# A change to a kernel

A Trainium2 kernel in raw Bass. Each change is traced through the code before it is run; then its result is given, and at the end why.

## The inputs

From the reference program:

~~~python
kernel_name = 'mk_adaln_d1_jaxref_r4_b06c38'
~~~

The reference program's inputs, by name, type and shape:

~~~text
L0_attn_x: float32 [1, 2048, 512]
L0_attn_w_qkv: float32 [512, 1536]
L0_attn_b_qkv: float32 [1536]
L0_attn_w_out: float32 [512, 512]
L0_attn_b_out: float32 [512]
L0_ffn_gate_up_packed: int32 [2816, 64]
L0_ffn_gate_up_scales: float16 [4, 2816]
L0_ffn_down_packed: int32 [512, 176]
L0_ffn_down_scales: float16 [11, 512]
L0_c: float32 [1, 512]
L0_wmod: float32 [512, 3072]
~~~

## The kernel

This version passes the check below. Parts that the changes do not touch are left out, as marked.

~~~python
from contextlib import ExitStack
import concourse.bass as bass
from concourse import mybir
P = 128
S, D, H = 2048, 512, 16
HD = D // H
KT = D // P
C = 512
TC = C // P
NC = S // C
ST = S // P
HG = P // HD
NG = H // HG
NI = 1408
IT = NI // P
GU = 2 * NI
WG = 16
NIB = 8
DN = IT * D // NG
# ... lines 20 to 24 left out
DOWN_SCALE = 2.0 ** 14
SA, CA, GA, SB, CB, GB = range(6)
F32, F32R = mybir.dt.float32, mybir.dt.float32r
F16, BF16, I32 = mybir.dt.float16, mybir.dt.bfloat16, mybir.dt.int32
# ... lines 29 to 31 left out
def attention_and_feed_forward(nc, io, keep):
# ... lines 33 to 36 left out
    PW = PC // PIECES
# ... lines 38 to 41 left out
    START = {(g, c): ROUND.index((g, c, 0)) for g in range(NG) for c in range(NC)}
# ... lines 43 to 51 left out
        first, end = (0, START[0, 3] - 3) if g == 0 else (START[g - 1, 3] - 2, START[g, 3] - 2)
# ... lines 53 to 84 left out
    def bank_width(c, t, b):
        return (t + 1) * P if b == c else C
# ... lines 87 to 101 stand in the diff
    QS = 4
    with ExitStack() as ctx:
        def sb(name, offset, shape, dt=F32):
            return nc.alloc_sbuf_tensor_at(name, shape, dt, offset=HOME + offset)
        def sem(name):
            return ctx.enter_context(nc.semaphore(name))
        q_st = [sb("q_st0", 0, [P, HG, S], F16), sb("q_st1", 69632, [P, HG, S], F16)]
        k_st = [sb("k_st0", 187008, [P, HG, S], F16), sb("k_st1", 86016, [P, HG, S], F16)]
        v_g = [sb("v_g0", 16384, [P, ST, P]), sb("v_g1", 102400, [P, ST, P])]
        w_gu_all = sb("w_gu", 24576, [P, KT * GU], F16)
        w_dn_all = sb("w_dn", 47104, [P, IT * D], F32R)
# ... lines 113 to 121 left out
        gate_rows = sb("gate_rows", 203392, [P, 2, D])
# ... lines 123 to 134 left out
        rstd = sb("rstd_c", 210784, [P, 2, TC])
        sq = sb("sq", 210816, [P, TC])
        rms = sb("rms", 210848, [P, 2, TC])
        folded = sb("folded", -64, [P, C // HD])
        wo_hi = sb("wo_hi", 0, [P, KT, D], F32R)
# ... lines 140 to 150 stand in the diff
        h1 = sb("h1", 108544, [P, 2, C])
        h1_hi = sb("h1_hi", 112640, [P, HB, C], F32R)
        h1_lo = sb("h1_lo", 118784, [P, HB, C], F32R)
        squares = sb("squares", 124928, [P, D])
# ... lines 155 to 176 left out
        w_gu = w_gu_all[:, :].rearrange("p (k n) -> p k n", k=KT)
        w_dn = w_dn_all[:, :].rearrange("p (t o) -> p t o", t=IT)
        sc_gu = sc[:, :].rearrange("p (o k) -> p o k", k=KT)
# ... lines 180 to 189 left out
        acc_ps = [acc0, acc1, acc2, acc3]
# ... lines 191 to 196 left out
        qkv_silu_done = sem("silu_done")
# ... lines 198 to 276 left out
        lo_loaded = [sem(f"lo_loaded{n}") for n in range(len(LO_PARTS))]
        consts_c = sem("consts_c")
# ... lines 279 to 287 stand in the diff
        bias_added = sem("bias_added")
# ... lines 289 to 292 left out
        sd_done = sem("sd_done_c")
        rstd_done = sem("rstd_done_c")
        xn_done = sem("xn_done_c")
        tp_done = sem("tp_done_c")
        ht_done = sem("ht_done_c")
        h_hi_done = sem("h_hi_done_c")
        h_lo_done = sem("h_lo_done_c")
        a_ready = sem("a_ready")
        a_read = sem("a_read")
        d_ready = sem("d_ready")
        d_read = sem("d_read")
        silu_done = sem("silu_done_c")
        h1_done = sem("h1_done")
# ... lines 306 to 313 stand in the diff
        normed = sem("normed")
        out_ready = sem("out_ready")
        last_row_out = sem("last_row_out")
        last_h1_done = sem("last_h1_done")
        last_h1_lo_done = sem("last_h1_lo_done")
# ... lines 319 to 334 stand in the diff
            sp.dma_start(shift[:, :], io["shifts"]).then_inc(shift_loaded, 16)
            def projections():
                for started in (*qk_out, *v_out):
                    sp.sem_inc(started, 1)
                def load_first(i):
                    cols = slice(i * C, (i + 1) * C)
# ... lines 341 to 354 left out
                def load_x(i):
                    sp.dma_start(qkv_xs[:, :, :], io["x"][bass.ds(i * C, C), :]
                                 .rearrange("(t p) d -> p t d", p=P)).then_inc(qkv_x_loaded, 16)
# ... lines 358 to 396 left out
            def spread(n):
# ... lines 398 to 401 left out
                sp.dma_start(recip[:, :],
# ... lines 403 to 432 stand in the diff
                    sp.dma_start(wo_stage[:, :, :], io["w_out"].rearrange("k p d -> p k d")).then_inc(wo_loaded, 16)
                    load_x(0)
                if at == Y0_AT:
                    sp.wait_ge(wo_split, 3 * KT)
                    sp.wait_ge(y_out[0], 8 * LAST * NC + 16)
                    load_y(0)
                for (g, c), start in START.items():
                    if at == start + STEPS[c] + FOLD:
                        fold(g * NC + c)
# ... lines 442 to 455 stand in the diff
            for started in (h1_done, h1_lo_done):
                pool.sem_inc(started, 1)
            pool.sem_inc(down_lo_done, 1)
# ... lines 459 to 462 left out
            def values(n):
                return code[:, n % 2, :].bitcast(F16).rearrange("p (w h) -> p w h", h=2)[:, :, 1]
            def down_count(n):
                return n // (2 * PIECES) * (2 * DOWN_PIECES) + n % (2 * PIECES)
            def unpack(n):
                g, p = PIECE_ORDER[n]
                pool.wait_ge(masked, n + 1)
                nc.gpsimd.tensor_tensor(w_gu_all[:, g * GU + p * PW:g * GU + (p + 1) * PW], values(n),
                                        full_scale[:, :].to_broadcast([P, PW]), ALU.mult).then_inc(decoded, 1)
            def unpack_down(n):
# ... lines 473 to 481 left out
                high = w_dn_all[:, at:at + PW]
# ... lines 483 to 499 left out
            def send(n):
                pool.wait_ge(y_done, n + 2)
                g, c = divmod(n, NC)
                pool.dma_start(io["y_cols"][g * P:(g + 1) * P, c * C:(c + 1) * C], y[:, c % 2, :])\
                    .then_inc(y_out[n % 2], 16)
            def gate_out_weights(k):
# ... lines 506 to 508 left out
                nc.gpsimd.tensor_tensor(wo_stage[:, k, :], wo_stage[:, k, :], gate_rows[:, 0, :], ALU.mult)\
                  .then_inc(wo_split, 1)
                pool.wait_ge(wo_split, 3 * k + 1)
                nc.gpsimd.tensor_copy(wo_hi[:, k, :], wo_stage[:, k, :]).then_inc(wo_split, 1)
# ... lines 513 to 550 stand in the diff
                nc.gpsimd.memset(qkv_eps[:, :], EPS).then_inc(const_done, 1)
# ... lines 552 to 573 left out
            for at in range(len(ROUND)):
                for (g, c), start in START.items():
                    if at == start + STEPS[c] + SEND:
                        send(g * NC + c)
# ... lines 578 to 583 left out
                        unpack(n)
# ... lines 585 to 601 stand in the diff
            act.sem_inc(y_copied, 1)
            act.sem_inc(sums_copied, 1)
            act.sem_inc(a_read, 1)
            entry = [0]
            def rows(g, c):
                act.wait_ge(sc_ready, entry[0] + 1)
                for j in range(HG):
                    nc.scalar.copy(q_st[g % 2][ROWM:ROWM + 1, j, c * C:(c + 1) * C],
# ... lines 610 to 619 left out
            def copy_out(g, c):
# ... lines 621 to 624 left out
                nc.scalar.copy(y[:, c % 2, :], y_ps[:, :]).then_inc(y_copied, 1)
                if n:
                    act.wait_ge(sums_out, 16 * n)
                nc.scalar.copy(sums_sb[:, :], sum_ps[:, :]).then_inc(sums_copied, 1)
            def deviation(i):
                act.wait_ge(mv_done, i * TC + TC)
                nc.scalar.activation(rstd[:, 0, :], mv[:, :, 1], ACT.Sqrt, bias=eps[:, 0:1]).then_inc(sd_done, 1)
            def modulate(i, f):
                act.wait_ge(tp_done, i * KT + f + 1)
# ... lines 634 to 702 stand in the diff
                if n == 6:
# ... lines 704 to 711 left out
            def projections():
                act.sem_inc(qk_evac, 2)
                act.sem_inc(qkv_ht_done, 1)
# ... lines 715 to 723 left out
                nc.scalar.activation(c_row[:, :], c_row[:, :], ACT.Silu).then_inc(qkv_silu_done, 1)
                nc.scalar.preload_act_table(ACT.Sqrt)
                def deviation(i):
                    act.wait_ge(qkv_mv_done, i * TC + TC)
                    nc.scalar.activation(qkv_rstd[:, 0, :], qkv_mv[:, :, 1], ACT.Sqrt, bias=qkv_eps[:, :]).then_inc(qkv_sd_done, 1)
                def modulate(i, tiles=range(KT)):
                    for f in tiles:
                        act.wait_ge(qkv_tp_done, i * KT + f + 2)
                        act.wait_ge(qkv_h_lo_done, i * KT + 1)
                        nc.scalar.activation(qkv_ht[:, f, :], tp[f][:, :], ACT.Identity, bias=mods[:, SA, f:f + 1],
                                             scale=mods[:, CA, f:f + 1]).then_inc(qkv_ht_done, 1)
# ... lines 735 to 747 left out
                def chunk(i, more):
                    for n in range(QK):
# ... lines 750 to 756 left out
                        nc.scalar.activation(qf[:, n % 2, :], qk_ps[n % 2][:, :], ACT.Identity,
                                             bias=bias_qk[:, n:n + 1],
                                             scale=HD ** -0.5 if n < KT else 1.0).then_inc(qk_evac, 1)
# ... lines 760 to 782 left out
            deviation(0)
            copy_out(LAST, NC - 1)
# ... lines 785 to 794 stand in the diff
                nc.scalar.activation(squares[:, :], acc_ps[t][:, :], ACT.Square,
                                     accum_out=sq[:, t:t + 1]).then_inc(rows_squared, 1)
                act.wait_ge(rows_squared, (NC - 1) * TC + t + 1)
                nc.scalar.activation(rms[:, 0, t:t + 1], sq[:, t:t + 1], ACT.Sqrt, bias=eps[:, 1:2],
                                     scale=DOWN_SCALE ** 2 / D).then_inc(rms_done, 1)
        @block.vector
        def _(dve):
            nc.vector.memset(ones[:, :], 1.0).then_inc(consts, 1)
            dve.sem_inc(mx_free, MX0 + XR)
            for started in (y_done, x1_done):
                dve.sem_inc(started, 1)
            dve.sem_inc(decoded, 2)
            dve.sem_inc(d_read, DB)
# ... lines 808 to 832 left out
            def invert_sums(n):
                dve.wait_ge(folded_loaded, 16 * (n + 1))
                nc.vector.reciprocal(folded[:, :], folded[:, :]).then_inc(recip_done, 1)
            def scale_heads(n):
                dve.wait_ge(recip_loaded, 16 * (n + 1))
                dve.wait_ge(y_copied, n + 2)
                nc.vector.tensor_tensor(y[:, n % NC % 2, :], y[:, n % NC % 2, :], recip[:, :], ALU.mult).then_inc(y_done, 1)
# ... lines 840 to 847 left out
            def split_y(i, t):
                if t == 0:
                    dve.wait_ge(y_loaded, i * 16 + 16)
                dve.wait_ge(prod_ready, i * TC + max(0, t - 1) + 1)
                cols = slice(t * P, (t + 1) * P)
                nc.vector.tensor_copy(y_hi[:, t % 2, :, :], xy[:, :, cols]).then_inc(y_hi_done, 1)
                dve.wait_ge(y_hi_done, i * TC + t + 1)
                nc.vector.tensor_tensor(y_lo[:, t % 2, :, :], xy[:, :, cols], y_hi[:, t % 2, :, :].bitcast(F32),
                                        ALU.subtract).then_inc(y_lo_done, 1)
            def residual(i, t):
                dve.wait_ge(prod_ready, i * TC + t + 2)
                dve.wait_ge(bias_added, i * TC + t + 1)
                nc.vector.tensor_tensor(row_tile(i, t), row_tile(i, t), front_bank(i, t)[:, :], ALU.add)\
                  .then_inc(x1_done, 1)
            def statistics(i, t):
                dve.wait_ge(x1_done, i * TC + t + 2)
                dve.sem_inc(rows_seen, 1)
                nc.vector.bn_stats(stats[:, t, :], row_tile(i, t)).then_inc(stats_done, 1)
# ... lines 866 to 916 stand in the diff
                for t in range(TC):
# ... lines 918 to 960 stand in the diff
                dve.sem_inc(qk_lo_done, 1)
                def statistics(i, t):
                    if i == 0:
                        dve.wait_ge(x0_loaded[t], 16)
                    elif t == 0:
                        dve.wait_ge(qkv_x_loaded, i * 16)
                    nc.vector.bn_stats(qkv_stats[:, t, :], qkv_xs[:, t, :]).then_inc(qkv_stats_done, 1)
                    dve.wait_ge(qkv_stats_done, i * TC + t + 1)
                    dve.sem_inc(stats_seen, 1)
                    nc.vector.bn_aggr(qkv_mv[:, t, :], qkv_stats[:, t, :]).then_inc(qkv_mv_done, 1)
                def normalize(i):
                    dve.wait_ge(qkv_sd_done, i + 1)
                    nc.vector.reciprocal(qkv_rstd[:, 1, :], qkv_rstd[:, 0, :]).then_inc(qkv_rstd_done, 1)
                    dve.wait_ge(qkv_rstd_done, i + 1)
                    dve.wait_ge(qkv_tp_done, i * KT + 1)
                    for t in range(TC):
                        nc.vector.tensor_scalar(qkv_xn[:, t, :], qkv_xs[:, t, :], qkv_mv[:, t, 0:1], qkv_rstd[:, 1, t:t + 1],
                                                ALU.subtract, ALU.mult).then_inc(qkv_xn_done, 1)
                def split_h(i, tiles=range(KT)):
                    if i > 1:
                        dve.wait_ge(qk_ready, (i - 1) * QK + 1)
                        dve.wait_ge(v_ready, (i - 1) * TC + 1)
                    for f in tiles:
                        dve.wait_ge(qkv_ht_done, i * KT + f + 2)
                        nc.vector.tensor_copy(qkv_h_hi[:, i % 2, f, :], qkv_ht[:, f, :]).then_inc(qkv_h_hi_done, 1)
                        dve.wait_ge(qkv_h_hi_done, i * KT + f + 1)
                        nc.vector.tensor_tensor(qkv_h_lo[:, i % 2, f, :], qkv_ht[:, f, :], qkv_h_hi[:, i % 2, f, :].bitcast(F32),
                                                ALU.subtract).then_inc(qkv_h_lo_done, 1)
# ... lines 989 to 1068 left out
            for at in range(len(ROUND)):
# ... lines 1070 to 1074 left out
                for part in range(KT):
                    a, b = len(todo) * part // KT, len(todo) * (part + 1) // KT
                    maxima(todo[a:b])
                    for (g, c), start in START.items():
                        if at == start + STEPS[c] + TURN and part == 0:
                            invert_sums(g * NC + c)
                        if at == start + STEPS[c] + SCALE and part == 0:
                            scale_heads(g * NC + c)
                    for n in PIECES_AT[at] if part % 2 == 0 else []:
                        decode(n, part // 2)
                if at in FRONT_AT:
                    t = FRONT_AT[at]
                    if t + 2 < TC:
# ... lines 1088 to 1100 stand in the diff
        def _(pe):
            pe.sem_inc(step_done, NSTEP + PR)
            pe.sem_inc(prod_ready, 1)
# ... lines 1104 to 1184 left out
            def sums(at):
# ... lines 1186 to 1189 left out
                for j in range(HG):
                    last = nc.tensor.matmul(sum_ps[j * HD:(j + 1) * HD, a:C], ones[:, :],
                                            prob[:, at % PR, j, a:C], start=(k == 0), stop=(k == STEPS[c] - 1),
# ... lines 1193 to 1199 stand in the diff
                    elif t == TC - 1:
                        pe.wait_ge(x1_done, 2)
                elif t:
                    pe.wait_ge(x1_done, i * TC + t + 1)
                pe.wait_ge(y_lo_done, i * TC + t + 1)
# ... lines 1205 to 1209 left out
            def transposes(i, f):
# ... lines 1211 to 1213 left out
                elif turn_bank(i, f) is f_ps:
                    pe.wait_ge(ht_done, i * KT + f)
# ... lines 1216 to 1272 stand in the diff
                pe.sem_inc(qk_ready, 1)
                pe.sem_inc(v_ready, 1)
# ... lines 1275 to 1282 left out
                def project(i, kind, n):
                    if i == 0:
                        pe.wait_ge(w_lo_done, slices_needed(kind, n))
# ... lines 1286 to 1289 left out
                    for f in range(KT):
                        if (kind, n) == UNITS[0]:
                            pe.wait_ge(qkv_h_lo_done, i * KT + f + 2)
                        if kind == "qk":
                            cols = slice(n * P, (n + 1) * P)
# ... lines 1295 to 1349 left out
            for f in range(KT):
# ... lines 1351 to 1360 stand in the diff
            return ctx.enter_context(nc.sbuf_tensor(name, shape, dt))
        keep = {
            "ident": sb("ident", [P, P]), "ident16": sb("ident16", [P, P], F16), "identb": sb("identb", [P, P], BF16),
# ... lines 1364 to 1366 left out
        io["w_dn_lo"] = nc.dram_tensor("w_dn_lo", [P, IT * D], F32R, kind="Internal").ap()
        for name, shape, dt in (("qk_parts", [2 * KT, 2, P, S], F16), ("v_rows", [S, D], F32), ("y_cols", [D, S], F32),
                                ("gate_row", [2, D], F32),
                                ("sums_row", [HG, C], F32), ("recip_row", [HG, C], F32)):
            io[name] = nc.dram_tensor(name, shape, dt, kind="Internal").ap()
        attention_and_feed_forward(nc, io, keep)
def kernel(L0_attn_x, L0_attn_w_qkv, L0_attn_b_qkv, L0_attn_w_out, L0_attn_b_out, L0_ffn_gate_up_packed,
# ... lines 1374 to 1382 left out
    gu = a["L0_ffn_gate_up_packed"][gu_order].T.reshape(KT, WG, GU)
    dn = a["L0_ffn_down_packed"][fo].T.reshape(IT, WG, D).transpose(1, 0, 2).reshape(WG, NG, DN).transpose(1, 0, 2)
# ... lines 1385 to 1402 left out
    io = {k: nc.dram_tensor(f"in_{k}", v.shape, mybir.dt.from_np(v.dtype), kind="ExternalInput").ap()
          for k, v in arrays.items()}
    io["out"] = nc.dram_tensor("out_0", (S, D), F32, kind="ExternalOutput").ap()
# ... lines 1406 to 1410 left out
~~~

## The check

Each version is built for the chip and then run in the instruction-level simulator with its race detector on. The run must end, and the outputs must be finite and agree with the reference within bounds. A version can fail by a data race, a semaphore race, a deadlock, NaN or inf, wrong values, a read of memory that it has not written, or a refusal by the build. The simulator fills memory that was never written with NaN and refuses most reads of bytes that still belong to an earlier tile.

## Change 1, to the kernel above

~~~diff
--- before.py
+++ after.py
@@ -87,15 +87,22 @@
     LAG = 2
     HB = LAG + 1
     DB = 2
-    NA, ND = IT * 2, IT * 2 * (KT - 1)
     TILE = [("gu", 0, 1), ("dn", 0), ("gu", 1, 1), ("slot", 0), ("gu", 0, 2), ("gu", 0, 0), ("dn", 1), ("gu", 1, 2),
             ("slot", 1), ("gu", 0, 3), ("gu", 1, 0), ("dn", 2), ("gu", 1, 3), ("dn", 3)]
-    TAIL_AT = {(1, 0): 0, (1, 1): 1, (2, 0): 2, (2, 1): 3}
-    PROD_AT = {(5, 0): 0, (5, 1): 1, (6, 0): 2, (6, 1): 3}
-    NORM_AT = 7
-    TP_AT = {(8, 1): 0, (9, 0): 1, (9, 1): 2, (10, 0): 3}
-    def d_place(o, s, k):
-        return (o * (KT - 1) + k - 1) * 2 + s
+    ACC_AT = {(1, 1): 0, (1, 2): 1, (2, 0): 2}
+    TAIL_AT = {(2, 1): 0, (2, 2): 1, (3, 1): 2, (3, 2): 3}
+    SPLIT_Y_AT = {(2, 1): 0, (2, 2): 1}
+    PROD_AT = {(3, 0): 0, (3, 1): 1, (4, 0): 2, (4, 1): 3}
+    ROOTS_AT = (5, 1)
+    NORM_AT = {(6, 1): (0, 1), (6, 2): (2, 3)}
+    TAIL_NORM_AT = {(6, 3): 0, (7, 1): 1, (7, 2): 2, (7, 3): 3}
+    TP_AT = {(7, 0): 0, (7, 1): 1, (8, 0): 2, (8, 1): 3}
+    SPLIT_H_AT = {(8, 1): 0, (8, 2): 1, (9, 1): 2, (9, 2): 3}
+    BIAS_ROWS_AT = {1: (0, 1), 2: (2, 3)}
+    FINISH_AT = {8: (0, 1), 9: (2, 3)}
+    NT = NC * IT
+    def d_place(n, s, k):
+        return n * (KT - 1) * 2 + (k - 1) * 2 + s
     LO_PARTS = ((0, 2), (2, 5), (5, IT))
     HOME = 18432
     QK = 2 * KT
@@ -140,11 +147,12 @@
         wo_lo = sb("wo_lo", 8192, [P, KT, D], F32R)
         wo_stage = sb("wo_stage", 16384, [P, KT, D])
         xy = sb("xy", 16384, [P, KT, C])
-        x1 = sb("x1", 187008, [P, 2 * TC, D])
+        x1 = [sb("x1_0", 187008, [P, TC, D]), sb("x1_1", 195200, [P, TC, D]), sb("x1_2", 135168, [P, TC, D])]
         y_hi = sb("y_hi", 165888, [P, 2, KT, P], F32R)
         y_lo = sb("y_lo", 169984, [P, 2, KT, P], F32R)
-        h_hi = sb("h_hi_c", 174080, [P, KT, C], F16)
-        h_lo = sb("h_lo_c", 178176, [P, KT, C], F16)
+        h_hi = [sb("h_hi_c0", 174080, [P, KT, C], F16), sb("h_hi_c1", 126976, [P, KT, C], F16)]
+        h_lo = [sb("h_lo_c0", 178176, [P, KT, C], F16), sb("h_lo_c1", 131072, [P, KT, C], F16)]
+        rows_out = sb("rows_out", 143360, [P, TC, D])
         w_dn_lo = sb("w_dn_lo_sb", 69632, [P, IT, D], F32R)
         ht = sb("ht_c", 92160, [P, KT, C])
         gu = sb("gu", 100352, [P, 2, 2, C])
@@ -279,9 +287,7 @@
         scaled = sem("scaled")
         gab_done = sem("gab_done")
         y_loaded = sem("y_loaded")
-        x_loaded = sem("x_loaded_c")
-        xy_free = sem("xy_free")
-        x_free = sem("x_free")
+        x_loaded = [sem(f"x_loaded_c{n}") for n in range(3)]
         y_hi_done = sem("y_hi_done")
         y_lo_done = sem("y_lo_done")
         prod_ready = sem("prod_ready")
@@ -306,8 +312,7 @@
         h1_hi_done = sem("h1_hi_done")
         h1_lo_done = sem("h1_lo_done")
         acc_ready = sem("acc_ready")
-        acc_by_act = sem("acc_by_act")
-        acc_by_dve = sem("acc_by_dve")
+        acc_copied = sem("acc_copied")
         rows_squared = sem("rows_squared")
         rms_done = sem("rms_done")
         rms_inv = sem("rms_inv")
@@ -319,16 +324,14 @@
         out_sent = sem("out_sent")
         block = ctx.enter_context(nc.Block())
         FIRST_BANKS = (f_ps, acc_ps[2], acc_ps[3], acc_ps[1])
-        def is_last_tile(i, o):
-            return isinstance(i, int) and (i, o) == (NC - 1, IT - 1)
+        def is_last_tile(n):
+            return n == NT - 1
         def front_bank(i, t):
-            return FIRST_BANKS[t % (TC - 1)] if isinstance(i, int) and i == 0 else f_ps
+            return FIRST_BANKS[t % (TC - 1)] if i == 0 else f_ps
         def turn_bank(i, f):
-            return FIRST_BANKS[f] if isinstance(i, int) and i == 0 else f_ps
-        def x1_rows(i, t, n=1):
-            return x1[:, bass.ds((i & 1) * TC + t, n), :]
+            return FIRST_BANKS[f] if i == 0 else f_ps
         def row_tile(i, t):
-            return x1_rows(i, t).rearrange("p a d -> p (a d)")
+            return x1[i % 3][:, t, :]
         @block.sync
         def _(sp):
             sp.dma_start(k_st[0][ROWM:ROWM + 1, :, :], io["minus_unit"]).then_inc(units_loaded[0], 16)
@@ -403,30 +406,19 @@
                              io["recip_row"].rearrange("j (a e) -> j a e", a=1).to_broadcast([HG, HD, C]))\
                   .then_inc(recip_loaded, 16)
             def load_y(i):
-                sp.dma_start(xy[:, :, :], io["y_cols"][:, bass.ds(i * C, C)]
+                sp.wait_ge(tp_done, i * KT)
+                sp.dma_start(xy[:, :, :], io["y_cols"][:, i * C:(i + 1) * C]
                              .rearrange("(f p) s -> p f s", p=P)).then_inc(y_loaded, 16)
             def load_x(i):
-                sp.dma_start(x1_rows(i, 0, TC), io["x"][bass.ds(i * C, C), :]
-                             .rearrange("(t p) d -> p t d", p=P)).then_inc(x_loaded, 16)
-            def tail(i, last=False):
+                sp.dma_start(x1[i % 3][:, :, :], io["x"][i * C:(i + 1) * C, :]
+                             .rearrange("(t p) d -> p t d", p=P)).then_inc(x_loaded[i % 3], 16)
+            def tail(i):
                 for t in range(TC):
-                    if last and t == TC - 1:
+                    if (i, t) == (NC - 1, TC - 1):
                         sp.wait_ge(last_row_out, 1)
                     else:
                         sp.wait_ge(out_ready, i * TC + t + 1)
-                    sp.dma_start(io["out"][bass.ds(i * C + t * P, P), :], ht[:, t, :]).then_inc(out_sent, 16)
-            def chunk(i, first, last):
-                if not last:
-                    sp.wait_ge(tp_done, i * KT + KT)
-                    sp.wait_ge(y_loaded, i * 16 + 16)
-                    sp.sem_inc(xy_free, 1)
-                    load_y(i + 1)
-                if not first:
-                    tail(i - 1)
-                if not last:
-                    sp.wait_ge(x_loaded, i * 16 + 16)
-                    sp.sem_inc(x_free, 1)
-                    load_x(i + 1)
+                    sp.dma_start(io["out"][i * C + t * P:i * C + (t + 1) * P, :], rows_out[:, t, :]).then_inc(out_sent, 16)
             for at in range(len(ROUND) + FOLD + 1):
                 if at == START[LAST, 0]:
                     sp.wait_ge(step_done, LAST * NSTEP + NSTEP + PR)
@@ -442,14 +434,20 @@
                     if at == start + STEPS[c] + SPREAD:
                         spread(g * NC + c)
             sp.wait_ge(y_out[1], 8 * LAST * NC + 16)
-            chunk(0, True, False)
+            load_y(1)
+            for i in range(1, 3):
+                load_x(i)
             spread(NG * NC - 1)
             for n in range(2):
                 sp.wait_ge(y_out[n], 8 * NG * NC)
-            with sp.Fori(1, NC - 1) as i:
-                chunk(i, False, False)
-            chunk(NC - 1, False, True)
-            tail(NC - 1, True)
+            for i in range(NC):
+                if i + 2 < NC:
+                    load_y(i + 2)
+                if i:
+                    tail(i - 1)
+                if i == 1:
+                    load_x(i + 2)
+            tail(NC - 1)
             sp.wait_ge(out_sent, 16 * NC * TC)
         @block.gpsimd
         def _(pool):
@@ -513,38 +511,42 @@
                 pool.wait_ge(wo_split, 3 * k + 2)
                 nc.gpsimd.tensor_tensor(wo_lo[:, k, :], wo_stage[:, k, :], wo_hi[:, k, :].bitcast(F32),
                                         ALU.subtract).then_inc(wo_split, 1)
-            def add_bias(i):
-                pool.wait_ge(gab_done, 1)
-                pool.wait_ge(x_loaded, i * 16 + 16)
-                for t in range(TC):
+            def add_bias(i, tiles):
+                if 0 in tiles:
+                    pool.wait_ge(gab_done, 1)
+                    pool.wait_ge(x_loaded[i % 3], i // 3 * 16 + 16)
+                for t in tiles:
                     nc.gpsimd.tensor_tensor(row_tile(i, t), row_tile(i, t), gab[:, :], ALU.add)\
                       .then_inc(bias_added, 1)
-            def hidden(i, o):
-                pool.wait_ge(silu_done, i * IT + o + 1)
-                pool.wait_ge(d_read, i * ND + DB + d_place(o, 1, KT - 1) + 1)
-                nc.gpsimd.tensor_tensor(h1[:, o % 2, :], h1[:, o % 2, :], gu[:, o % 2, 1, :], ALU.mult)\
+            def hidden(n):
+                pool.wait_ge(silu_done, n + 1)
+                pool.wait_ge(d_read, DB + d_place(n, 1, KT - 1) + 1)
+                nc.gpsimd.tensor_tensor(h1[:, n % 2, :], h1[:, n % 2, :], gu[:, n % 2, 1, :], ALU.mult)\
                   .then_inc(h1_done, 1)
-            def low(i, o):
-                pool.wait_ge(h1_hi_done, i * IT + o + 1)
-                nc.gpsimd.tensor_tensor(h1_lo[:, o % HB, :], h1[:, o % 2, :], h1_hi[:, o % HB, :].bitcast(F32),
+            def low(n):
+                pool.wait_ge(h1_hi_done, n + 1)
+                nc.gpsimd.tensor_tensor(h1_lo[:, n % HB, :], h1[:, n % 2, :], h1_hi[:, n % HB, :].bitcast(F32),
                                         ALU.subtract).then_inc(h1_lo_done, 1)
-            def finish(i, tiles=range(TC)):
+            def finish(i, tiles):
                 for t in tiles:
                     pool.wait_ge(normed, i * TC + t + 1)
-                    nc.gpsimd.tensor_tensor(ht[:, t, :], ht[:, t, :], row_tile(i, t), ALU.add).then_inc(out_ready, 1)
+                    nc.gpsimd.tensor_tensor(rows_out[:, t, :], rows_out[:, t, :], row_tile(i, t), ALU.add)\
+                      .then_inc(out_ready, 1)
             OVER = [n for n in range(NG * NC - NC, NG * NC) if START[LAST, n % NC] + STEPS[n % NC] + SEND >= len(ROUND)]
-            def chunk(i, first, last):
-                for o in range(IT + 1):
-                    if o >= 1 and not (last and o == IT):
-                        hidden(i, o - 1)
-                        low(i, o - 1)
-                    if not first and o == 3:
-                        finish(i - 1)
-                    if not last and o == 4:
-                        add_bias(i + 1)
-                    if first and o == 9:
-                        for n in OVER:
-                            send(n)
+            def feed_forward():
+                for n in range(NT):
+                    i, o = divmod(n, IT)
+                    if n:
+                        hidden(n - 1)
+                        low(n - 1)
+                    if i < NC - 1:
+                        add_bias(i + 1, BIAS_ROWS_AT.get(o, ()))
+                    if i:
+                        finish(i - 1, FINISH_AT.get(o, ()))
+                    elif o == 7:
+                        for y_n in OVER:
+                            send(y_n)
+                finish(NC - 1, range(TC - 1))
             def masks():
                 ident, ident16, identb = keep["ident"], keep["ident16"], keep["identb"]
                 mask_qk, mask_kq = keep["mask_qk"], keep["mask_kq"]
@@ -585,17 +587,13 @@
                 if at in WO_AT:
                     gate_out_weights(WO_AT[at])
                 if at == BIAS_AT:
-                    add_bias(0)
+                    add_bias(0, range(TC))
             pool.wait_ge(step_done, NG * NSTEP + NSTEP + PR)
             pool.wait_ge(down_out, 16 * NG * DOWN_PIECES)
             for (a, b), loaded in zip(LO_PARTS, lo_loaded):
                 pool.dma_start(w_dn_lo[:, a:b, :], io["w_dn_lo"].rearrange("p (t o) -> p t o", t=IT)[:, a:b, :])\
                   .then_inc(loaded, 16)
-            chunk(0, True, False)
-            with pool.Fori(1, NC - 1) as i:
-                chunk(i, False, False)
-            chunk(NC - 1, False, True)
-            finish(NC - 1, range(TC - 1))
+            feed_forward()
         @block.scalar
         def _(act):
             act.sem_inc(prob_ready, 1)
@@ -634,69 +632,69 @@
                 nc.scalar.activation(ht[:, f, :], turn_bank(i, f)[:, :], ACT.Identity,
                                      bias=keep["ffn_mod"][:, 0, f:f + 1],
                                      scale=keep["ffn_mod"][:, 1, f:f + 1]).then_inc(ht_done, 1)
-            def first_sum(i, o, s):
-                act.wait_ge(h1_done, i * IT + max(0, o - 1) + 1)
-                act.wait_ge(a_ready, i * NA + 2 * o + s + 1)
-                nc.scalar.activation(gu[:, o % 2, s, :], a_ps[:, :], ACT.Copy,
-                                     scale=sc_gu[:, s * IT + o, 0:1]).then_inc(a_read, 1)
-            def silu(i, o):
-                act.wait_ge(d_read, i * ND + DB + d_place(o, 0, KT - 1) + 1)
-                act.wait_ge(h1_lo_done, i * IT + max(0, o - 1) + 1)
-                nc.scalar.activation(h1[:, o % 2, :], gu[:, o % 2, 0, :], ACT.Silu).then_inc(silu_done, 1)
-            def high(i, o):
-                if is_last_tile(i, o):
+            def first_sum(n, s):
+                act.wait_ge(h1_done, max(n, 1))
+                act.wait_ge(a_ready, 2 * n + s + 1)
+                nc.scalar.activation(gu[:, n % 2, s, :], a_ps[:, :], ACT.Copy,
+                                     scale=sc_gu[:, s * IT + n % IT, 0:1]).then_inc(a_read, 1)
+            def silu(n):
+                act.wait_ge(d_read, DB + d_place(n, 0, KT - 1) + 1)
+                act.wait_ge(h1_lo_done, max(n, 1))
+                nc.scalar.activation(h1[:, n % 2, :], gu[:, n % 2, 0, :], ACT.Silu).then_inc(silu_done, 1)
+            def high(n):
+                if is_last_tile(n):
                     act.wait_ge(last_h1_done, 1)
                 else:
-                    act.wait_ge(h1_done, i * IT + o + 2)
-                nc.scalar.activation(h1_hi[:, o % HB, :], h1[:, o % 2, :], ACT.Copy).then_inc(h1_hi_done, 1)
-            def acc_out(i):
-                act.wait_ge(h_lo_done, i * KT + 2 * KT)
-                for t in (1, 3):
-                    act.wait_ge(acc_ready, i * TC + t + 1)
-                    nc.scalar.copy(ht[:, t, :], acc_ps[t][:, :]).then_inc(acc_by_act, 1)
+                    act.wait_ge(h1_done, n + 2)
+                nc.scalar.activation(h1_hi[:, n % HB, :], h1[:, n % 2, :], ACT.Copy).then_inc(h1_hi_done, 1)
+            def acc_out(i, t):
+                if i and t == 0:
+                    act.wait_ge(out_sent, i * (16 * TC))
+                act.wait_ge(acc_ready, i * TC + t + 1)
+                nc.scalar.copy(rows_out[:, t, :], acc_ps[t][:, :]).then_inc(acc_copied, 1)
             def square_rows(i, t):
-                if t % 2:
-                    act.wait_ge(acc_by_act, i * 2 + t // 2 + 1)
-                else:
-                    act.wait_ge(acc_by_dve, i * 2 + t // 2 + 1)
+                act.wait_ge(acc_copied, i * TC + t + 1)
                 if t:
                     act.wait_ge(rows_squared, i * TC + t)
-                nc.scalar.activation(squares[:, :], ht[:, t, :], ACT.Square,
+                nc.scalar.activation(squares[:, :], rows_out[:, t, :], ACT.Square,
                                      accum_out=sq[:, t:t + 1]).then_inc(rows_squared, 1)
             def root(i):
                 act.wait_ge(rows_squared, i * TC + TC)
                 nc.scalar.activation(rms[:, 0, :], sq[:, :], ACT.Sqrt, bias=eps[:, 1:2], scale=DOWN_SCALE ** 2 / D)\
                   .then_inc(rms_done, 1)
-            def chunk(i, first, last):
-                if not first:
-                    acc_out(i - 1)
+            def feed_forward():
+                def between(i, o, place):
+                    if i and i <= NC - 1:
+                        if (o, place) in ACC_AT:
+                            acc_out(i - 1, ACC_AT[o, place])
+                            if ACC_AT[o, place] == 2:
+                                acc_out(i - 1, 3)
+                        if (o, place) in TAIL_AT:
+                            square_rows(i - 1, TAIL_AT[o, place])
+                        if (o, place) == ROOTS_AT:
+                            root(i - 1)
+                    if i < NC - 1:
+                        if (o, place) == ROOTS_AT:
+                            deviation(i + 1)
+                        if (o, place) in TP_AT:
+                            modulate(i + 1, TP_AT[o, place])
                 for s in range(2):
-                    first_sum(i, 0, s)
-                for o in range(IT + 1):
-                    if o >= 1:
-                        silu(i, o - 1)
-                    if (o, 0) in TAIL_AT and not first:
-                        square_rows(i - 1, TAIL_AT[o, 0])
-                    if (o, 0) in TP_AT and not last:
-                        modulate(i + 1, TP_AT[o, 0])
-                    if o + 1 < IT:
-                        first_sum(i, o + 1, 0)
-                    if o >= 1:
-                        high(i, o - 1)
-                    if last and o == IT:
+                    first_sum(0, s)
+                for n in range(NT + 1):
+                    i, o = divmod(n, IT)
+                    if n:
+                        silu(n - 1)
+                    between(i, o, 0)
+                    if n + 1 < NT:
+                        first_sum(n + 1, 0)
+                    if n:
+                        high(n - 1)
+                    if n == NT:
                         nc.scalar.preload_act_table(ACT.Sqrt)
-                    if (o, 1) in TAIL_AT and not first:
-                        square_rows(i - 1, TAIL_AT[o, 1])
-                        if TAIL_AT[o, 1] == TC - 1:
-                            root(i - 1)
-                    if (o, 1) in TP_AT and not last:
-                        if TP_AT[o, 1] == 0 and not first:
-                            act.wait_ge(out_sent, i * (16 * TC))
-                        modulate(i + 1, TP_AT[o, 1])
-                    if o + 1 < IT:
-                        first_sum(i, o + 1, 1)
-                    if o == NORM_AT and not last:
-                        deviation(i + 1)
+                    between(i, o, 1)
+                    if n + 1 < NT:
+                        first_sum(n + 1, 1)
+                    between(i, o, 2)
             def load(g, n):
                 s = g % 2
                 act.wait_ge(step_done, (g - 1) * NSTEP + NSTEP + PR)
@@ -785,10 +783,7 @@
             act.wait_ge(scaled, 1)
             for f in range(KT):
                 modulate(0, f)
-            chunk(0, True, False)
-            with act.Fori(1, NC - 1) as i:
-                chunk(i, False, False)
-            chunk(NC - 1, False, True)
+            feed_forward()
             for t in range(TC):
                 act.wait_ge(acc_ready, (NC - 1) * TC + t + 1)
                 act.wait_ge(rows_squared, (NC - 1) * TC + t)
@@ -866,51 +861,45 @@
                 dve.wait_ge(stats_done, i * TC + t + 1)
                 dve.sem_inc(rows_seen, 1)
                 nc.vector.bn_aggr(mv[:, t, :], stats[:, t, :]).then_inc(mv_done, 1)
-            def normalize(i):
-                dve.wait_ge(sd_done, i + 1)
-                nc.vector.reciprocal(rstd[:, 1, :], rstd[:, 0, :]).then_inc(rstd_done, 1)
-                dve.wait_ge(rstd_done, i + 1)
-                dve.wait_ge(y_lo_done, i * TC + TC)
-                for t in range(TC):
+            def normalize(i, tiles):
+                if 0 in tiles:
+                    dve.wait_ge(sd_done, i + 1)
+                    nc.vector.reciprocal(rstd[:, 1, :], rstd[:, 0, :]).then_inc(rstd_done, 1)
+                    dve.wait_ge(rstd_done, i + 1)
+                    dve.wait_ge(y_lo_done, i * TC + TC)
+                for t in tiles:
                     nc.vector.tensor_scalar(xy[:, t, :], row_tile(i, t), mv[:, t, 0:1], rstd[:, 1, t:t + 1],
                                             ALU.subtract, ALU.mult).then_inc(xn_done, 1)
-            def split_h(i):
-                for f in range(KT):
-                    dve.wait_ge(ht_done, i * KT + f + 1)
-                    nc.vector.tensor_copy(h_hi[:, f, :], ht[:, f, :]).then_inc(h_hi_done, 1)
-                    dve.wait_ge(h_hi_done, i * KT + f + 1)
-                    nc.vector.tensor_tensor(h_lo[:, f, :], ht[:, f, :], h_hi[:, f, :],
-                                            ALU.subtract).then_inc(h_lo_done, 1)
-            def add_group(i, o, s, k):
-                n = d_place(o, s, k)
-                dve.wait_ge(d_ready, i * ND + n + 1)
+            def split_h(i, f):
+                dve.wait_ge(ht_done, i * KT + f + 1)
+                nc.vector.tensor_copy(h_hi[i % 2][:, f, :], ht[:, f, :]).then_inc(h_hi_done, 1)
+                dve.wait_ge(h_hi_done, i * KT + f + 1)
+                nc.vector.tensor_tensor(h_lo[i % 2][:, f, :], ht[:, f, :], h_hi[i % 2][:, f, :],
+                                        ALU.subtract).then_inc(h_lo_done, 1)
+            def add_group(n, s, k):
+                m = d_place(n, s, k)
+                dve.wait_ge(d_ready, m + 1)
                 if k == 1:
-                    dve.wait_ge(a_read, i * NA + 2 * o + s + 2)
+                    dve.wait_ge(a_read, 2 * n + s + 2)
                 else:
-                    dve.wait_ge(d_read, i * ND + DB + d_place(o, s, k - 1) + 1)
-                nc.vector.scalar_tensor_tensor(out=gu[:, o % 2, s, :], in0=d_ps[n % DB][:, :],
-                                               scalar=sc_gu[:, s * IT + o, k:k + 1], in1=gu[:, o % 2, s, :],
+                    dve.wait_ge(d_read, DB + d_place(n, s, k - 1) + 1)
+                nc.vector.scalar_tensor_tensor(out=gu[:, n % 2, s, :], in0=d_ps[m % DB][:, :],
+                                               scalar=sc_gu[:, s * IT + n % IT, k:k + 1], in1=gu[:, n % 2, s, :],
                                                op0=ALU.mult, op1=ALU.add).then_inc(d_read, 1)
-            def acc_out(i):
-                for t in (0, 2):
-                    dve.wait_ge(acc_ready, i * TC + t + 1)
-                    nc.vector.tensor_copy(ht[:, t, :], acc_ps[t][:, :]).then_inc(acc_by_dve, 1)
-            def tail_norm(i, tiles):
-                if 0 in tiles:
+            def tail_norm(i, t):
+                if t == 0:
                     dve.wait_ge(rms_done, i + 1)
                     nc.vector.reciprocal(rms[:, 1, :], rms[:, 0, :]).then_inc(rms_inv, 1)
                     dve.wait_ge(rms_inv, i + 1)
-                for t in tiles:
-                    nc.vector.scalar_tensor_tensor(out=ht[:, t, :], in0=ht[:, t, :], scalar=rms[:, 1, t:t + 1],
-                                                   in1=gate_rows[:, 1, :], op0=ALU.mult, op1=ALU.mult)\
-                      .then_inc(normed, 1)
-            def hidden_last(i, o):
-                dve.wait_ge(silu_done, i * IT + o + 1)
-                dve.wait_ge(d_read, i * ND + DB + d_place(o, 1, KT - 1) + 1)
-                nc.vector.tensor_tensor(h1[:, o % 2, :], h1[:, o % 2, :], gu[:, o % 2, 1, :], ALU.mult)\
+                nc.vector.scalar_tensor_tensor(out=rows_out[:, t, :], in0=rows_out[:, t, :], scalar=rms[:, 1, t:t + 1],
+                                               in1=gate_rows[:, 1, :], op0=ALU.mult, op1=ALU.mult).then_inc(normed, 1)
+            def hidden_last(n):
+                dve.wait_ge(silu_done, n + 1)
+                dve.wait_ge(d_read, DB + d_place(n, 1, KT - 1) + 1)
+                nc.vector.tensor_tensor(h1[:, n % 2, :], h1[:, n % 2, :], gu[:, n % 2, 1, :], ALU.mult)\
                   .then_inc(last_h1_done, 1)
-                dve.wait_ge(h1_hi_done, i * IT + o + 1)
-                nc.vector.tensor_tensor(h1_lo[:, o % HB, :], h1[:, o % 2, :], h1_hi[:, o % HB, :].bitcast(F32),
+                dve.wait_ge(h1_hi_done, n + 1)
+                nc.vector.tensor_tensor(h1_lo[:, n % HB, :], h1[:, n % 2, :], h1_hi[:, n % HB, :].bitcast(F32),
                                         ALU.subtract).then_inc(last_h1_lo_done, 1)
             def rows_last(i):
                 dve.wait_ge(out_sent, i * (16 * TC))
@@ -918,43 +907,41 @@
                     dve.wait_ge(rms_done, i + t + 1)
                     nc.vector.reciprocal(rms[:, 1, t:t + 1], rms[:, 0, t:t + 1]).then_inc(rms_inv, 1)
                     dve.wait_ge(rms_inv, i + t + 1)
-                    nc.vector.scalar_tensor_tensor(out=ht[:, t, :], in0=acc_ps[t][:, :], scalar=rms[:, 1, t:t + 1],
+                    nc.vector.scalar_tensor_tensor(out=rows_out[:, t, :], in0=acc_ps[t][:, :], scalar=rms[:, 1, t:t + 1],
                                                    in1=gate_rows[:, 1, :], op0=ALU.mult, op1=ALU.mult)\
                       .then_inc(normed, 1)
                 dve.wait_ge(normed, i * TC + TC)
-                nc.vector.tensor_tensor(ht[:, TC - 1, :], ht[:, TC - 1, :], row_tile(i, TC - 1), ALU.add)\
+                nc.vector.tensor_tensor(rows_out[:, TC - 1, :], rows_out[:, TC - 1, :], row_tile(i, TC - 1), ALU.add)\
                   .then_inc(last_row_out, 1)
-            def chunk(i, first, last):
-                if not first:
-                    acc_out(i - 1)
-                for o in range(IT):
+            def prepare(i, o, k):
+                place = o * (KT - 1) + k - 1
+                for (tile, slot), t in PROD_AT.items():
+                    after = place - (tile * (KT - 1) + slot)
+                    if after == 0:
+                        residual(i, t)
+                    if after == 1:
+                        statistics(i, t)
+                    if after == 2 and t + 2 < TC:
+                        split_y(i, t + 2)
+                if (o, k) in SPLIT_Y_AT:
+                    split_y(i, SPLIT_Y_AT[o, k])
+                normalize(i, NORM_AT.get((o, k), ()))
+                if (o, k) in SPLIT_H_AT:
+                    split_h(i, SPLIT_H_AT[o, k])
+            def feed_forward():
+                for n in range(NT):
+                    i, o = divmod(n, IT)
                     for k in range(1, KT):
                         for s in range(2):
-                            add_group(i, o, s, k)
-                        if not first and (o, k) == (3, 1):
-                            tail_norm(i - 1, (2, 3))
-                        if not last:
-                            place = o * (KT - 1) + k - 1
-                            for (tile, slot), t in PROD_AT.items():
-                                after = place - (tile * (KT - 1) + slot)
-                                if after == 0:
-                                    residual(i + 1, t)
-                                if after == 1:
-                                    statistics(i + 1, t)
-                                if after == 2 and t + 2 < TC:
-                                    split_y(i + 1, t + 2)
-                            if o == 3 and k < KT - 1:
-                                split_y(i + 1, k - 1)
-                    if not first and o == 2:
-                        tail_norm(i - 1, (0, 1))
-                    if first and o == 4:
-                        invert_sums(NG * NC - 1)
-                    if first and o == 7:
-                        scale_heads(NG * NC - 1)
-                    if not last and o == NORM_AT:
-                        normalize(i + 1)
-                if not last:
-                    split_h(i + 1)
+                            add_group(n, s, k)
+                        if i < NC - 1:
+                            prepare(i + 1, o, k)
+                        if i and (o, k) in TAIL_NORM_AT:
+                            tail_norm(i - 1, TAIL_NORM_AT[o, k])
+                        if (n, k) == (1, 1):
+                            invert_sums(NG * NC - 1)
+                        if (n, k) == (5, 1):
+                            scale_heads(NG * NC - 1)
             def projections():
                 dve.sem_inc(v_evac, 2)
                 dve.sem_inc(qkv_h_lo_done, 1)
@@ -1088,13 +1075,11 @@
                         split_y(0, t + 2)
                     residual(0, t)
                     statistics(0, t)
-            normalize(0)
-            split_h(0)
-            chunk(0, True, False)
-            with dve.Fori(1, NC - 1) as i:
-                chunk(i, False, False)
-            chunk(NC - 1, False, True)
-            hidden_last(NC - 1, IT - 1)
+            normalize(0, range(TC))
+            for f in range(KT):
+                split_h(0, f)
+            feed_forward()
+            hidden_last(NT - 1)
             dve.wait_ge(gate_scaled, 1)
             rows_last(NC - 1)
         @block.tensor
@@ -1193,7 +1178,7 @@
                                             tile_position=(0, j * HD))
                 last.then_inc(step_done, 1)
             def out_product(i, t):
-                if isinstance(i, int) and i == 0:
+                if i == 0:
                     if t == 0:
                         pe.wait_ge(wo_split, 3 * KT)
                         pe.wait_ge(mx_free, MX0 + XR + len(UNIT))
@@ -1216,57 +1201,60 @@
                 for t in range(TC):
                     last = nc.tensor.transpose(turn_bank(i, f)[:, t * P:(t + 1) * P], xy[:, t, f * P:(f + 1) * P], ident[:, :])
                 last.then_inc(tp_done, 1)
-            def group_sum(i, o, s, k):
+            def group_sum(n, s, k):
+                i, o = divmod(n, IT)
                 cols = slice((s * IT + o) * P, (s * IT + o + 1) * P)
                 if o == s == 0:
                     pe.wait_ge(h_lo_done, i * KT + k + 1)
                 if k:
-                    n = d_place(o, s, k)
-                    if isinstance(i, int) and i == 0 and n == 0:
+                    m = d_place(n, s, k)
+                    if m == 0:
                         pe.wait_ge(y_copied, NG * NC + 1)
                         pe.wait_ge(sums_copied, NG * NC + 1)
-                    pe.wait_ge(d_read, i * ND + n + 1)
-                    out, ready = d_ps[n % DB], d_ready
+                    pe.wait_ge(d_read, m + 1)
+                    out, ready = d_ps[m % DB], d_ready
                 else:
-                    pe.wait_ge(a_read, i * NA + 2 * o + s + 1)
+                    pe.wait_ge(a_read, 2 * n + s + 1)
                     out, ready = a_ps, a_ready
-                nc.tensor.matmul(out[:, :], w_gu[:, k, cols], h_hi[:, k, :], start=True, stop=False)
-                nc.tensor.matmul(out[:, :], w_gu[:, k, cols], h_lo[:, k, :], start=False, stop=True)\
+                nc.tensor.matmul(out[:, :], w_gu[:, k, cols], h_hi[i % 2][:, k, :], start=True, stop=False)
+                nc.tensor.matmul(out[:, :], w_gu[:, k, cols], h_lo[i % 2][:, k, :], start=False, stop=True)\
                   .then_inc(ready, 1)
-            def down(i, t, r, first):
+            def down(n, r):
+                i, t = divmod(n, IT)
                 if r == 0:
-                    if is_last_tile(i, t):
+                    if is_last_tile(n):
                         pe.wait_ge(last_h1_lo_done, 1)
                     else:
-                        pe.wait_ge(h1_lo_done, i * IT + t + 2)
-                if t == 0 and not first:
-                    pe.wait_ge(acc_by_act if r % 2 else acc_by_dve, (i - 1) * 2 + r // 2 + 1)
+                        pe.wait_ge(h1_lo_done, n + 2)
+                if t == 0 and i:
+                    pe.wait_ge(acc_copied, (i - 1) * TC + r + 1)
                 for (a, _), loaded in zip(LO_PARTS, lo_loaded):
-                    if (t, r) == (a, 0) and first:
+                    if (n, r) == (a, 0):
                         pe.wait_ge(loaded, 16)
                 toks = slice(r * P, (r + 1) * P)
-                nc.tensor.matmul(acc_ps[r][:, :], h1_hi[:, t % HB, toks], w_dn[:, t, :], start=(t == 0), stop=False)
-                nc.tensor.matmul(acc_ps[r][:, :], h1_hi[:, t % HB, toks], w_dn_lo[:, t, :], start=False, stop=False)
-                last = nc.tensor.matmul(acc_ps[r][:, :], h1_lo[:, t % HB, toks], w_dn[:, t, :], start=False,
+                nc.tensor.matmul(acc_ps[r][:, :], h1_hi[:, n % HB, toks], w_dn[:, t, :], start=(t == 0), stop=False)
+                nc.tensor.matmul(acc_ps[r][:, :], h1_hi[:, n % HB, toks], w_dn_lo[:, t, :], start=False, stop=False)
+                last = nc.tensor.matmul(acc_ps[r][:, :], h1_lo[:, n % HB, toks], w_dn[:, t, :], start=False,
                                         stop=(t == IT - 1))
                 if t == IT - 1:
                     last.then_inc(acc_ready, 1)
-            def chunk(i, first, last):
+            def feed_forward():
                 for s in range(2):
-                    group_sum(i, 0, s, 0)
-                for o in range(IT + LAG):
+                    group_sum(0, s, 0)
+                for n in range(NT + LAG):
+                    i, o = divmod(n, IT)
                     for kind, *which in TILE:
-                        if kind == "gu" and o + (which[1] == 0) < IT:
-                            group_sum(i, o + (which[1] == 0), *which)
-                        if kind == "dn" and o >= LAG:
-                            down(i, o - LAG, which[0], first)
-                        if kind == "slot":
+                        if kind == "gu" and n + (which[1] == 0) < NT:
+                            group_sum(n + (which[1] == 0), *which)
+                        if kind == "dn" and n >= LAG:
+                            down(n - LAG, which[0])
+                        if kind == "slot" and i < NC - 1:
                             at = (o, which[0])
-                            if at in PROD_AT and not last:
+                            if at in PROD_AT:
                                 if PROD_AT[at] == 0:
                                     pe.wait_ge(ht_done, i * KT + KT)
                                 out_product(i + 1, PROD_AT[at])
-                            if at in TP_AT and not last:
+                            if at in TP_AT:
                                 transposes(i + 1, TP_AT[at])
             def projections():
                 pe.sem_inc(qkv_tp_done, 1)
@@ -1351,10 +1339,7 @@
                 transposes(0, f)
             pe.wait_ge(decoded, NPIECE + 2)
             pe.wait_ge(down_hi_done, NG * DOWN_PIECES)
-            chunk(0, True, False)
-            with pe.Fori(1, NC - 1) as i:
-                chunk(i, False, False)
-            chunk(NC - 1, False, True)
+            feed_forward()
 def adaln_layer(nc, io):
     with ExitStack() as ctx:
         def sb(name, shape, dt=F32):
~~~

### Trace

1. Hunks in order.
   - Constants: NA and ND go; `d_place` takes a global tile number n; new schedule tables; NT = 44.
   - SBUF: `x1` becomes three tiles; `h_hi` and `h_lo` become pairs; `rows_out` is new.
   - Semaphores: `x_loaded` becomes three; `xy_free`, `x_free`, `acc_by_act` and `acc_by_dve` go; `acc_copied` is new.
   - Sync: `load_y` gains a `tp_done` wait; `load_x` uses i % 3; `tail` sends `rows_out`; straight loops replace `Fori`.
   - GpSimd: `add_bias`, `hidden`, `low`, `finish` and the overflow sends are renumbered and moved.
   - ScalarE: `first_sum`, `silu`, `high` renumbered; all of `acc_out` moves here.
   - VectorE: normalization, `split_h`, `tail_norm` spread over slots; `invert_sums` and `scale_heads` earlier.
   - TensorE: one stream of 44 tiles plus LAG.

2. Bytes, relative to HOME. h_hi_c1 is 126976–131072, h_lo_c1 131072–135168, x1_2 135168–143360, rows_out 143360–151552. `squares` ends at 126976 and `y_hi` begins at 165888, so no printed feed-forward buffer is touched. x1_0 and x1_1 cover the old x1 exactly (187008–203392). Which attention buffers held 126976–151552 is in lines left out.

3. Could load_x(2) land while attention still reads? `sp.wait_ge(tp_done, i * KT)` in load_y(1) waits for 4, the last transpose of chunk 0. TensorE issues those after its attention matmuls, and the Trainium skill's TensorE page says MATMULs complete in program order. VectorE reaches `normalize(0, range(TC))` only after its round loop. Late `y` sends are not covered by this wait, but their addresses are not printed. That point stays open, without evidence of a fault.

4. Ring of x1. Chunks 0, 1, 2, 3 use tiles 0, 1, 2, 0. load_x(3) follows tail(0), which waits `out_ready` 1 to 4, so `finish(0)` has read every row of x1_0. `add_bias(3)` waits x_loaded[0] >= 3 // 3 * 16 + 16 = 32, which is both loads. Chunks 1 and 2 are in flight together, but on different semaphores, so neither count can be filled by the other.

5. xy. load_y(1), (2), (3) wait tp_done 4, 8, 12, so the transposes of the preceding chunk have read xy. load_y(3) also needs the last y columns: `sp.wait_ge(y_out[n], 8 * NG * NC)` is 128 on each of two semaphores, eight sends of 16. For load_y(1), y_out[1] >= 112 is the send of number 13. load_y(0) waits for zero, which is met at once.

6. Does SP block in a circle? After load_y(1) it issues both x loads, then spread(15). VectorE meets `invert_sums` at n = 1 and `scale_heads` at n = 5; GpSimd sends at n = 7. None of those needs chunk 2's y. If send(13) were among OVER, VectorE's split_y(1, 0) at (2, 1) would hang; the old code had split_y(1, 0) at o = 3 before a send at o = 9, so it too would have hung, and OVER cannot hold 13.

7. Tile ring. first_sum(n) waits `h1_done` >= max(n, 1). With one initial increment this means hidden(n-2) has finished reading gu[n % 2]. silu(n) waits `h1_lo_done` >= max(n, 1), so low(n-2) is done with h1[n % 2]. At the old chunk edge n = 11, 11 % 2 = 1 and tile 9 is the previous user; the waits of 11 cover it. At n = 43, hidden(41) and low(41) are covered.

8. h1_hi has three slots. high(n-1) replaces tile n-4, which TensorE reads in down(n-4) during its tile n-2. On ScalarE, first_sum(n+1, 0) has already waited for a matmul of TensorE tile n, later in program order. At n = 44 there is no such first_sum; silu(43) waits for all of tile 43's sums, and down(40) is in tile 42. That edge closes as well.

9. d banks. m = 6n + 2(k-1) + s; TensorE waits d_read >= m + 1 with DB = 2 initially, so add m-2 is done with bank m % 2. VectorE adds in the same order of m. For k = 1, a_read >= 2n + s + 2 is one initial plus first_sum(n, s).

10. The removed `act.wait_ge(h_lo_done, i * KT + 2 * KT)` raises a question: may modulate(i+1, f) overwrite ht before split_h(i, f) reads it? modulate waits tp_done for chunk i+1, reached through transposes of rows that VectorE normalizes after split_h(i). Independently, group_sum waits `h_lo_done` up to i*KT + 4 in chunk i's first tile, and its sums gate silu on ScalarE. The read is complete long before.

11. h_hi[(i+1) % 2] is rewritten at tiles 8 and 9 of chunk i. Its readers are chunk i-1's matmuls; the d groups are behind `d_ready` and the a group behind `a_read`, both waited by VectorE adds. Safe. group_sum for the next chunk's tile 0 waits h_lo_done on the s = 0 pass, and TILE puts s = 0 before s = 1 for each k.

12. Accumulators. down(i*11 - 1) runs in tile o = 1 of chunk i and raises acc_ready. ScalarE copies bank 0 at (1, 1), bank 1 at (1, 2), banks 2 and 3 at (2, 0). TensorE's next start=True, in tile o = 2, waits `acc_copied` >= (i-1)*4 + r + 1. Copies come in order t = 0 to 3, so the count names the bank. At (1, 1), dn 0 needs low of two tiles back, already served; at (2, 0), dn 3 of tile o = 1 needs nothing of ScalarE later than its o = 1. No cycle, and no bank shared in time.

13. rows_out. acc_out(1, 0) waits out_sent 64, acc_out(2, 0) waits 128, rows_last waits 192. SP issues tail(0) after tp_done 12 (chunk 1, tile 8), well ahead of chunk 2's o = 1. square_rows wait acc_copied; root waits rows_squared; tail_norm waits rms_done, so the squares are read before rewriting. finish waits normed. For the last chunk normed begins at 12, finish takes 13 to 15 and last_row_out the fourth row.

14. Front work, chunk i+1. split_y at (2, 1), (2, 2); products in slots (3, 0), (3, 1), (4, 0), (4, 1). VectorE place 9 is (3, 1) for residual 0, 10 for residual 1, 11 for split_y 2, 12 for split_y 3 and residual 2, 13 for residual 3, 14 for its statistics. Product 2 needs split_y 2 at (3, 3), fed by tile 3; product 3 needs (4, 1), fed by two groups issued before slot 0. Deviation at ScalarE (5, 1) then has mv; normalize at (6, 1) has sd; transposes at (7, 0) have xn.

15. Transposes share f_ps, each waiting ht_done of the one before. transposes 1 at (7, 1) needs modulate 0 at ScalarE (7, 0), behind silu(6); transposes 2 at (8, 0) needs high(6), served by GpSimd n = 7 before its sends. VectorE split_h at (8, 1) to (9, 2) follows each modulate. No engine waits on its own later work.

16. Edges: at n = 44 ScalarE has i = 4, so both branches of `between` skip. rows_squared is 12 and rms_done 3 before the final loop, matching `(NC - 1) * TC + t` and `i + t + 1`. LO_PARTS waits fall at n = 0, 2, 5.

17. Weighing: every printed count and ring closes. The riskiest new access is the DMA of load_x(2) into 135168–143360, ordered by `sp.wait_ge(tp_done, i * KT)`; earlier tenants there are unprinted, which leaves some chance of a data race. The forecast is a pass.

Verdict before the run: it passes the check (chance of passing: 80 in 100).

### Result

The version passed the check. It also gave the right result on a Trainium2 chip.

## Why change 1 passed

A near version failed with a semaphore race:

~~~text
SemaphoreRace: Pool (I-763) waits for semaphore $203 x_loaded_c >= 32, which can be met by SP (I-443) (incremented it to 32) and also by SP (I-444) (incremented it to 48): on hardware the wait may pass after either.
~~~

From that version to this one:

~~~diff
--- before.py
+++ after.py
@@ -288,5 +288,5 @@
         gab_done = sem("gab_done")
         y_loaded = sem("y_loaded")
-        x_loaded = sem("x_loaded_c")
+        x_loaded = [sem(f"x_loaded_c{n}") for n in range(3)]
         y_hi_done = sem("y_hi_done")
         y_lo_done = sem("y_lo_done")
@@ -412,5 +412,5 @@
             def load_x(i):
                 sp.dma_start(x1[i % 3][:, :, :], io["x"][i * C:(i + 1) * C, :]
-                             .rearrange("(t p) d -> p t d", p=P)).then_inc(x_loaded, 16)
+                             .rearrange("(t p) d -> p t d", p=P)).then_inc(x_loaded[i % 3], 16)
             def tail(i):
                 for t in range(TC):
@@ -515,5 +515,5 @@
                 if 0 in tiles:
                     pool.wait_ge(gab_done, 1)
-                    pool.wait_ge(x_loaded, i * 16 + 16)
+                    pool.wait_ge(x_loaded[i % 3], i // 3 * 16 + 16)
                 for t in tiles:
                     nc.gpsimd.tensor_tensor(row_tile(i, t), row_tile(i, t), gab[:, :], ALU.add)\
~~~

The easiest place to break is the prefetch of x. SP runs `for i in range(1, 3): load_x(i)` with no wait between the two DMAs, so chunks 1 and 2 are in flight together.

The near version counted every load on one `x_loaded`, and `add_bias(1)` waited 1·16+16 = 32. The message says that wait on `x_loaded_c` "can be met by SP (I-443)" and "also by SP (I-444)"; those are load_x(1) and load_x(2), since each load adds 16 and load_x(0) gave the first 16. The deciding rule stands in the message and in the Trainium skill's DMA page: two DMAs in flight must not share a semaphore on which a wait counts only the earlier one, because early increments of the later one can fill the count while the earlier is still landing. On a chip, `add_bias(1)` could read stale rows; the near version on a chip is not run.

Here `.then_inc(x_loaded[i % 3], 16)` and `pool.wait_ge(x_loaded[i % 3], i // 3 * 16 + 16)` give loads 1 and 2 separate semaphores, each waited at 16. Load 3 reuses semaphore 0 for 32, but SP issues it after `tail(0)`, whose `out_ready` waits follow `finish(0)`, itself behind `add_bias(0)`, which waited for 16. The two loads on that semaphore are thus ordered.

The trace in hindsight. The forecast was right. Step 4 decided it: it named the two loads in flight and the separate semaphores, the very fault of the near version, though step 17 ranked the address of load_x(2) as riskier.

Step 8 is false where it says "silu(43) waits for all of tile 43's sums". The wait is DB + d_place(43, 0, 3) + 1 = 2 + 262 + 1 = 265; the last add, m = 263, brings `d_read` to 266. The edge still closes, since the matmuls that the add of m = 262 reads follow down(40) in TensorE order. Step 8 also passes over n = 43, where `n + 1 < NT` already fails and no first_sum(44, 0) stands before high(42); that edge closes through first_sum(43, s), whose matmuls TensorE issues in its tile 42, after down(39) in tile 41.

Steps 2 and 3 left earlier tenants of 126976–151552 open, and step 6 could only infer from the old kernel that OVER does not hold 13, because the lines that fix its members are left out. The pass settles these for the simulator, and the chip gave the right result.

To carry over. When a change issues several DMA loads ahead, check that any two which can be in flight together count on different semaphores, unless each wait on the shared one counts both, and that otherwise the increments of a reused semaphore's next load are ordered after the wait for the earlier load or after that load's own increments.
